# A change to a kernel

A Trainium2 kernel in raw Bass. Each change is traced through the code before it is run; then its result is given, and at the end why.

## The inputs

The reference program's inputs, by name, type and shape:

~~~text
L0_attn_a_x: float32 [16, 256, 128]
L0_attn_a_Wq: float32 [128, 128]
L0_attn_a_bq: float32 [128]
L0_attn_a_Wk: float32 [128, 128]
L0_attn_a_bk: float32 [128]
L0_attn_a_Wv: float32 [128, 128]
L0_attn_a_bv: float32 [128]
L0_attn_a_Wo: float32 [128, 128]
L0_attn_a_bo: float32 [128]
L0_attn_a_rw: float32 [16, 8, 64]
L0_attn_b_Wq: float32 [128, 128]
L0_attn_b_bq: float32 [128]
L0_attn_b_Wk: float32 [128, 128]
L0_attn_b_bk: float32 [128]
L0_attn_b_Wv: float32 [128, 128]
L0_attn_b_bv: float32 [128]
L0_attn_b_Wo: float32 [128, 128]
L0_attn_b_bo: float32 [128]
L0_ffn_wqkv: float32 [2, 128, 1536]
L0_ffn_q_scale: float32 [2, 64]
L0_ffn_k_scale: float32 [2, 64]
L0_ffn_wo: float32 [2, 512, 128]
L0_ffn_ln_g: float32 [2, 128]
L0_ffn_ln_b: float32 [2, 128]
L0_ffn_w1: float32 [2, 128, 682]
L0_ffn_b1: float32 [2, 682]
L0_ffn_w2: float32 [2, 341, 128]
L0_ffn_b2: float32 [2, 128]
~~~

## The kernel

This version passes the check below. Parts that the changes do not touch are left out, as marked.

~~~python
from contextlib import ExitStack
import numpy as np
import concourse.bass as bass
from concourse import mybir
F32 = mybir.dt.float32
F32R = mybir.dt.float32r
BF16 = mybir.dt.bfloat16
ACT = mybir.ActivationFunctionType
ALU = mybir.AluOpType
AX = mybir.AxisListType
P = 128
SEQS, SEQ, DIM = 16, 256, 128
TOK = SEQS * SEQ
PAIR = 2 * SEQ
PAIRS = TOK // PAIR
DEPTH = 2
HEADS, DH, WINDOW = 8, 64, 64
INNER = HEADS * DH
CHUNKS = INNER // P
# ... lines 20 to 25 left out
def rotary_tables():
    half = np.arange(0, DH, 2, dtype=np.float64)
    freq = 1.0 / 10000.0 ** (half / DH)
    t = np.arange(SEQ, dtype=np.float64)
    ang = t[:, None] * freq[None]
    base = (half + 0.4 * DH) / (1.4 * DH)
    scale = base[None] ** ((t - SEQ // 2) / (WINDOW // 2))[:, None]
    two = lambda a: np.concatenate([a, a], 1).T
    cos, sin, scale = two(np.cos(ang)), two(np.sin(ang)), two(scale)
    sign = np.where(np.arange(DH) < DH // 2, -1.0, 1.0)[:, None]
    qk_scale = 8.0
    tabs = [cos * scale * qk_scale, sign * sin * scale * qk_scale, cos / scale, sign * sin / scale]
    return np.stack([np.concatenate([a, a], 0) for a in tabs]).astype(np.float32)
def window_masks():
    i = np.arange(P)[:, None]
    m0 = i - np.arange(P)[None]
    m1 = (P + i) - (WINDOW + np.arange(3 * WINDOW)[None])
    return np.concatenate([np.where((d >= 0) & (d <= WINDOW), 0.0, MASKED) for d in (m0, m1)], 1)
def constants():
    return {
        "c_rot": rotary_tables(),
        "c_mask": window_masks().astype(np.float32),
# ... lines 48 to 53 stand in the diff
        @block.sync
        def _(sp):
            sp.dma_start(K.ident[:], K.d["c_ident"]).then_inc(K.s.const_in, 16)
            sp.dma_start(K.tok[:], K.d["L0_attn_a_x"].rearrange("b (u p) c -> p (b u) c", p=P)).then_inc(K.s.x_in, 16)
            sp.dma_start(K.rot[:], K.d["c_rot"].rearrange("k p t -> p k t")).then_inc(K.s.const_in, 16)
            sp.dma_start(K.rsum[:, 0, 0, 0:P + 192], K.d["c_mask"]).then_inc(K.s.const_in, 16)
            sp.dma_start(K.mean_w[:], K.d["c_mean"]).then_inc(K.s.const_in, 16)
            sp.dma_start(K.head_w[:], K.d["c_head"]).then_inc(K.s.const_in, 16)
            sp.wait_ge(K.s.const_in, 16 * 5)
        @block.gpsimd
        def _(pool):
            for semaphore in K.s.primed:
                pool.sem_inc(semaphore, 1)
            pool.memset(K.eps[:], EPS_LN)
            pool.memset(K.ssb[:], SS_BIAS)
            pool.memset(K.rsb[:], float(20.0 * np.log(2.0)))
        @block.tensor
        def _(pe):
            pe.wait_ge(K.s.const_in, 16 * 5)
            pe.wait_ge(K.s.x_in, 16)
            for j in range(PAIRS):
                if j >= 2:
                    pe.wait_ge(K.s.xt_out, j - 1)
                for q in range(4):
                    mm = pe.transpose(K.proj[j % 2][:, q * P:(q + 1) * P], K.tok[:, 4 * j + q, :], K.ident[:])
                mm.then_inc(K.s.xt_done, 1)
        @block.vector
        def _(dve):
            dve.wait_ge(K.s.const_in, 16 * 5)
            dve.tensor_copy(K.mask[:], K.rsum[:, 0, 0, 0:P + 192])
            dve.tensor_copy(K.identb[:], K.ident[:])
            for j in range(PAIRS):
                dve.wait_ge(K.s.xt_done, j + 1)
                dve.tensor_copy(K.X[:, j * PAIR:(j + 1) * PAIR], K.proj[j % 2][:]).then_inc(K.s.xt_out, 1)
def store_block(nc, K):
    with nc.Block() as block:
        @block.vector
        def _(dve):
            for j in range(PAIRS):
                sl = slice(j * PAIR, (j + 1) * PAIR)
                dve.tensor_tensor(K.X[:, sl], K.X[:, sl], K.Y[:, sl], ALU.add).then_inc(K.s.fin_sum, 1)
            for j in range(PAIRS):
                dve.wait_ge(K.s.fin_t, j + 1)
                dve.tensor_copy(K.tok[:, 4 * j:4 * j + 4, :], K.proj[j % 2][:].rearrange("p (q c) -> p q c", c=P)).then_inc(K.s.fin_out, 1)
        @block.tensor
        def _(pe):
            for j in range(PAIRS):
                pe.wait_ge(K.s.fin_sum, j + 1)
                if j >= 2:
                    pe.wait_ge(K.s.fin_out, j - 1)
                for q in range(4):
                    t0 = j * PAIR + q * P
                    mm = pe.transpose(K.proj[j % 2][:, q * P:(q + 1) * P], K.X[:, t0:t0 + P], K.ident[:])
                mm.then_inc(K.s.fin_t, 1)
        @block.sync
        def _(sp):
            out = K.out.rearrange("b (u p) c -> p (b u) c", p=P)
            for j in range(PAIRS):
                sp.wait_ge(K.s.fin_out, j + 1)
                sp.dma_start(out[:, 4 * j:4 * j + 4, :], K.tok[:, 4 * j:4 * j + 4, :]).then_inc(K.s.stored, 16)
            sp.wait_ge(K.s.stored, 16 * PAIRS)
def norm_block(nc, K, n, add_y=False, shift=False, affine=False, split=False):
    S = K.s
    HALF_RUN = PAIRS // 2
    src = K.Y if shift else K.X
    if shift:
        with nc.Block() as block:
            @block.gpsimd
            def _(pool):
                pool.memset(K.lns[:], 0.0)
    with nc.Block() as block:
        @block.gpsimd
        def _(pool):
            with pool.Fori(0, HALF_RUN) as i:
                g = n * HALF_RUN + i
                for b in range(2):
                    t0 = (i * 2 + b) * PAIR
                    if shift:
                        if b == 0:
                            pool.wait_ge(S.ln_cent, 1 + 2 * g)
                        pool.tensor_copy(K.lns[0:64, b], src[0:64, bass.ds(t0, PAIR)])
                        a = src[64:128, bass.ds(t0, PAIR)].rearrange("p (s t) -> p s t", s=2)
                        o = K.lns[64:128, b].rearrange("p (s t) -> p s t", s=2)
                        pool.tensor_copy(o[:, :, 1:SEQ], a[:, :, 0:SEQ - 1]).then_inc(S.ln_src, 1)
                    elif add_y:
                        if b == 0:
                            pool.wait_ge(S.ln_cent, 1 + 2 * g)
                        pool.tensor_tensor(K.lns[:, b], K.X[:, bass.ds(t0, PAIR)], K.Y[:, bass.ds(t0, PAIR)], ALU.add).then_inc(S.ln_src, 1)
                    else:
                        if b == 0:
                            pool.wait_ge(S.ln_cent, 1 + 2 * g)
                        pool.tensor_copy(K.lns[:, b], K.X[:, bass.ds(t0, PAIR)]).then_inc(S.ln_src, 1)
        @block.tensor
        def _(pe):
            with pe.Fori(0, HALF_RUN) as i:
                g = n * HALF_RUN + i
                for b in range(2):
                    pe.wait_ge(S.ln_src, 2 * g + b + 1)
                    pe.wait_ge(S.ln_cent, 1 + 2 * g + b)
                    pe.matmul(K.proj[b][:], K.mean_w[:], K.lns[:, b], start=True, stop=True).then_inc(S.ln_mean, 1)
                for b in range(2):
                    pe.wait_ge(S.ln_sq, 2 * g + b + 1)
                    pe.matmul(K.sc[b][:], K.mean_w[:], K.lnq[:, b], start=True, stop=True).then_inc(S.ln_var, 1)
        @block.scalar
        def _(act):
            act.preload_act_table_set("natural_log_exp_and_others")
            with act.Fori(0, HALF_RUN) as i:
                g = n * HALF_RUN + i
                for b in range(2):
                    act.wait_ge(S.ln_cent, 1 + 2 * g + b + 1)
                    act.activation(K.lnq[:, b], K.lnd[:, b], ACT.Square).then_inc(S.ln_sq, 1)
                for b in range(2):
                    act.wait_ge(S.ln_var, 2 * g + b + 1)
                    act.activation(K.lnl[:, b], K.sc[b][:], ACT.Ln, bias=K.eps[:]).then_inc(S.ln_log, 1)
                    act.wait_ge(S.ln_log, 2 * g + b + 1)
                    act.activation(K.lnr[:, b], K.lnl[:, b], ACT.Exp, scale=-0.5).then_inc(S.ln_rstd, 1)
        @block.vector
        def _(dve):
            with dve.Fori(0, HALF_RUN) as i:
# ... lines 173 to 180 left out
                for b in range(2):
                    t0 = (i * 2 + b) * PAIR
                    sl = bass.ds(t0, PAIR)
                    dve.wait_ge(S.ln_rstd, 2 * g + b + 1)
                    out = K.lnf[:, b] if (split or affine) else K.Y[:, sl]
                    dve.tensor_tensor(out, K.lnd[:, b], K.lnr[:, b], ALU.mult).then_inc(S.ln_nrm, 1)
                    if affine:
                        dve.wait_ge(S.ln_nrm, 1 + 2 * g + b + 1)
                        dve.tensor_scalar(K.lng[:, b], K.lnf[:, b], K.colp[:, 0:1], K.colp[:, 1:2], ALU.mult, ALU.add).then_inc(S.ln_aff, 1)
                for b in range(2):
                    if split:
                        t0 = (i * 2 + b) * PAIR
                        sl = bass.ds(t0, PAIR)
# ... lines 194 to 198 left out
                        dve.tensor_copy(K.HI[:, sl], val[:, b]).then_inc(S.ln_hi, 1)
                        dve.wait_ge(S.ln_hi, 2 * (K.split_n * HALF_RUN + i) + b + 1)
                        dve.tensor_tensor(K.LO[:, sl], val[:, b], K.HI[:, sl].bitcast(F32), ALU.subtract)
def weights_block(nc, K, l, n):
    S = K.s
# ... lines 204 to 206 left out
    with nc.Block() as block:
        @block.sync
        def _(sp):
# ... lines 210 to 230 left out
            for dst, src in loads:
                sp.dma_start(dst, src).then_inc(S.w_in, 16)
            K.n_loads = len(loads)
        @block.vector
        def _(dve):
# ... lines 236 to 248 left out
            for k in range(2):
# ... lines 250 to 253 left out
                sl = K.wqk_lo[:, 2 * k + 1].rearrange("p (h a d) -> p h a d", a=2, d=32)
# ... lines 255 to 258 left out
UNITS = 3
EXPS_AFTER = (4, 6, 8)
def attention_block(nc, K, n):
    S = K.s
# ... lines 263 to 265 left out
    with nc.Block() as block:
        @block.tensor
        def _(pe):
            with pe.Fori(0, PAIRS) as p:
# ... lines 270 to 275 left out
                for t in range(4):
# ... lines 277 to 280 left out
                    sl = slice(t * P, (t + 1) * P)
                    split_product(K.proj[t % 2][:], (K.hhi[:, sl], K.hlo[:, sl]), (K.wv_hi[:], K.wv_lo[:])).then_inc(S.proj, 1)
                for k in range(CHUNKS + 2):
                    if k < CHUNKS:
                        for j in range(4):
# ... lines 286 to 289 left out
                            sl = slice(k * P, (k + 1) * P)
                            split_product(K.proj[j % 2][:], (K.wqk_hi[:, j, sl], K.wqk_lo[:, j, sl]),
                                          (K.hhi[:], K.hlo[:])).then_inc(S.proj, 1)
                    if 1 <= k <= CHUNKS:
# ... lines 294 to 296 left out
                        for u in range(UNITS):
# ... lines 298 to 300 left out
                            bank = K.sc[x % 2]
                            if u == 0:
                                pe.matmul(bank[:].rearrange("p (a j) -> p a j", a=4), K.identb[:],
                                          K.mask[:, 0:P].unsqueeze(1).broadcast_to([P, 4, P]), start=True, stop=False)
                                for s in range(2):
                                    mm = pe.matmul(bank[:, s * 256:(s + 1) * 256].rearrange("p (e j) -> p e j", e=2),
                                                   K.qrot[:, b, s * SEQ:s * SEQ + P],
                                                   K.kpad[:, b, :, s * SEQ:s * SEQ + P], start=False, stop=(s == 1))
                            else:
# ... lines 310 to 313 left out
                                mm = pe.matmul(out, K.qrot[:, b, s * SEQ + P:(s + 1) * SEQ],
# ... lines 315 to 415 left out
        def _(pool):
            with pool.Fori(0, PAIRS) as p:
                g = n * PAIRS + p
                for k in range(CHUNKS):
                    for j in range(2):
                        pool.wait_ge(S.prod, 1 + 16 * g + 4 * k + 2 * j + 2)
                        pool.tensor_tensor(K.rsum[:, k % 2, j], K.pa[:, k % 2, j], K.pb[:, k % 2, j], ALU.add).then_inc(S.rsum, 1)
        @block.vector
        def _(dve):
            with dve.Fori(0, PAIRS) as p:
# ... lines 426 to 437 left out
                for k in range(CHUNKS + 2):
# ... lines 439 to 448 left out
                    if 1 <= k <= CHUNKS:
                        c = k - 1
                        for u in range(UNITS):
# ... lines 452 to 456 left out
                            else:
                                src = bank[:, 0:384].rearrange("p (e j) -> p e j", e=2)
                                dst = K.nmax[:, c % 2, 4 * (u - 1) + 2:4 * (u - 1) + 4]
# ... lines 460 to 486 left out
def geglu_block(nc, K, n):
    S = K.s
    NM = len(HID_CHUNKS)
    with nc.Block() as block:
        @block.tensor
        def _(pe):
            with pe.Fori(0, PAIRS // 2) as i:
                g = n * (PAIRS // 2) + i
                def down(b, m):
# ... lines 496 to 499 left out
                    mm = pe.matmul(K.ob[:], K.w2[0:hn, m], K.u[0:hn, (3 * b + m) % 2], start=(m == 0), stop=(m == NM - 1))
                    mm.then_inc(S.dn, 1)
                for b in range(2):
                    sl = bass.ds((i * 2 + b) * PAIR, PAIR)
                    for m, (h0, hn) in enumerate(HID_CHUNKS):
                        x = 3 * b + m
                        for side in (1, 0):
                            bank = (K.proj if side else K.sc)[x % 2]
# ... lines 508 to 512 left out
                            pe.matmul(bank[0:hn, :], K.w1_lo[:, lo:lo + hn], K.HI[:, sl], start=False, stop=True).then_inc(S.up, 1)
# ... lines 514 to 517 left out
        def _(act):
            act.preload_act_table_set("gelu_and_others")
            with act.Fori(0, PAIRS // 2) as i:
                g = n * (PAIRS // 2) + i
                for x in range(6):
# ... lines 523 to 527 left out
                    act.activation(K.gl[0:hn, x % 2], K.proj[x % 2][0:hn, :], ACT.Gelu,
                                   bias=K.colb[0:hn, 2 * m + 1:2 * m + 2]).then_inc(S.gl, 1)
        @block.vector
        def _(dve):
            with dve.Fori(0, PAIRS // 2) as i:
                g = n * (PAIRS // 2) + i
                def residual(b):
                    sl = bass.ds((i * 2 + b) * PAIR, PAIR)
                    dve.wait_ge(S.dn, 6 * g + 3 * b + 3)
                    dve.scalar_tensor_tensor(K.Y[:, sl], K.ob[:], K.colp[:, 2:3], K.Y[:, sl], ALU.add, ALU.add).then_inc(S.ff_y, 1)
                for x in range(6):
# ... lines 539 to 542 left out
                    if x >= 2:
                        dve.wait_ge(S.dn, 6 * g + x - 1)
                    dve.scalar_tensor_tensor(K.u[0:hn, x % 2], K.sc[x % 2][0:hn, :], K.colb[0:hn, 2 * m:2 * m + 1],
                                             K.gl[0:hn, x % 2], ALU.add, ALU.mult).then_inc(S.u, 1)
# ... lines 547 to 551 left out
A_M = A_FEAT // P
A_EPS = 1e-6
A_OUT = 2 * A_DK + 2
def linear_attention_block(nc, K, A):
    S = K.s
    d = K.d
    names = ("Wq", "Wk", "Wv", "Wo")
    with nc.Block() as block:
        @block.gpsimd
        def _(pool):
            pool.memset(A.bd[:], 0.0).then_inc(S.a_zero, 1)
            pool.memset(A.kvbd[:], 0.0)
            pool.memset(A.v[:], 1.0)
            pool.memset(A.eps[:], A_EPS)
        @block.sync
        def _(sp):
            for k, name in enumerate(names):
                sp.dma_start(A.w[:, k], d["L0_attn_a_" + name]).then_inc(S.a_in, 16)
            for k, name in enumerate(("bq", "bk", "bo")):
                sp.dma_start(A.b[:, k:k + 1], d["L0_attn_a_" + name].rearrange("(p o) -> p o", o=1)).then_inc(S.a_in, 16)
            sp.dma_start(A.bv[:], d["L0_attn_a_bv"].partition_broadcast(P)).then_inc(S.a_in, 16)
            sp.wait_ge(S.a_zero, 1)
            for h in range(A_HEADS):
                sp.dma_start(A.bd[h * A_DK:(h + 1) * A_DK, h * A_F:(h + 1) * A_F], d["L0_attn_a_rw"][h]).then_inc(S.a_in, 16)
        @block.vector
        def _(dve):
            dve.wait_ge(S.a_in, 16 * (8 + A_HEADS))
            dve.tensor_copy(A.w_hi[:], A.w[:, 0:3]).then_inc(S.a_whi, 1)
            dve.tensor_copy(A.bd_hi[:], A.bd[:]).then_inc(S.a_whi, 1)
            dve.wait_ge(S.a_whi, 2)
            dve.tensor_tensor(A.w_lo[:], A.w[:, 0:3], A.w_hi[:].bitcast(F32), ALU.subtract)
            dve.tensor_tensor(A.bd_lo[:], A.bd[:], A.bd_hi[:].bitcast(F32), ALU.subtract)
    with nc.Block() as block:
        @block.tensor
        def _(pe):
            with pe.Fori(0, PAIRS) as g:
                sl = bass.ds(g * PAIR, PAIR)
# ... lines 589 to 597 left out
                for t in range(4):
                    ts = slice(t * P, (t + 1) * P)
                    mm = split_product(K.sc[0][:, ts], (A.yhi[:, ts], A.ylo[:, ts]), (A.w_hi[:, 2], A.w_lo[:, 2]))
                mm.then_inc(S.a_v, 1)
                def key_values(s):
# ... lines 603 to 608 left out
                    for m in range(A_M):
                        for u in range(2):
                            t = 2 * s + u
                            mm = pe.matmul(K.pt[s][:, m * 17:(m + 1) * 17], A.kp[:, t, m * P:(m + 1) * P], A.v[:, t, m],
                                           start=(u == 0), stop=(u == 1))
                    mm.then_inc(S.a_kv, 1)
                for x in range(8):
                    t, half = x // 2, x % 2
# ... lines 617 to 633 left out
                for s in range(2):
                    bank = (K.ss, K.ob)[s]
                    pe.wait_ge(S.a_on, 1 + 2 * g + s)
                    pe.wait_ge(S.a_bd, 8 * g + 4 * s + 4)
                    for u in range(2):
                        for m in range(A_M):
                            t = 2 * s + u
                            o = u * A_M * A_OUT + m * A_OUT
                            mm = pe.matmul(bank[:, o:o + A_OUT], A.qp[:, m, t * P:(t + 1) * P], A.kvbd[:, s, m],
                                           start=True, stop=True)
                    mm.then_inc(S.a_o, 1)
                pe.wait_ge(S.a_on, 1 + 2 * g + 2)
                for t in range(4):
                    mm = pe.transpose(K.pt[0][:, t * P:(t + 1) * P], A.on[:, t], K.ident[:])
                mm.then_inc(S.a_t, 1)
                pe.wait_ge(S.a_te, 1 + g + 1)
                pe.matmul(K.pt[1][:], A.w[:, 3], A.ot[:], start=True, stop=True).then_inc(S.a_w, 1)
        @block.scalar
        def _(act):
            with act.Fori(0, PAIRS) as g:
                for j in range(2):
# ... lines 655 to 658 left out
                    dst = (A.qhi, A.khi)[j]
                    act.activation(dst[:], K.proj[j][:], ACT.Identity, bias=A.b[:, j:j + 1]).then_inc(S.a_hi, 1)
                for x in range(8):
# ... lines 662 to 664 left out
                    t, half = x // 2, x % 2
                    act.activation(A.kr[:, t, half * 512:(half + 1) * 512], K.sc[(x + 1) % 2][:], ACT.Relu).then_inc(S.a_kr, 1)
                act.wait_ge(S.a_t, 1 + g + 1)
                act.copy(A.ot[:], K.pt[0][:]).then_inc(S.a_te, 1)
        @block.gpsimd
        def _(pool):
            with pool.Fori(0, PAIRS) as g:
                for x in range(8):
                    t, half = x // 2, x % 2
                    hs = slice(half * 512, (half + 1) * 512)
                    pool.wait_ge(S.a_kr, 1 + 8 * g + x + 1)
                    pool.tensor_tensor(A.kp[:, t, hs], A.kr[:, t, hs], A.eps[:].broadcast_to([P, 512]), ALU.add).then_inc(S.a_ke, 1)
        @block.vector
        def _(dve):
            with dve.Fori(0, PAIRS) as g:
                sl = bass.ds(g * PAIR, PAIR)
                dve.wait_ge(S.a_v, 1 + g)
                dve.tensor_copy(A.yhi[:], K.HI[:, sl])
                dve.tensor_copy(A.ylo[:], K.LO[:, sl]).then_inc(S.a_yc, 1)
                for j in range(2):
                    hi, lo = ((A.qhi, A.qlo), (A.khi, A.klo))[j]
                    dve.wait_ge(S.a_hi, 2 * g + j + 1)
                    dve.scalar_tensor_tensor(lo[:], K.proj[j][:], A.b[:, j:j + 1], hi[:].bitcast(F32),
                                             ALU.add, ALU.subtract).then_inc(S.a_lo, 1)
                dve.wait_ge(S.a_v, 1 + g + 1)
                dve.wait_ge(S.a_kv, 1 + 2 * g)
                for t in range(4):
                    ins = dve.tensor_tensor(A.v[:, t, :, 0:16], K.sc[0][:, t * P:(t + 1) * P].rearrange("p (m d) -> p m d", d=16),
                                            A.bv[:].rearrange("p (m d) -> p m d", d=16), ALU.add)
                ins.then_inc(S.a_vb, 1)
                def diagonal(s):
# ... lines 696 to 698 left out
                    kv = K.pt[s][:, 0:A_M * 17].rearrange("p (m d) -> p m d", d=17)
                    for e in range(2):
                        r = slice(64 * e, 64 * e + 64)
                        dve.tensor_copy(A.kvbd[r, s, :, 8 * e:8 * e + 8], kv[r, :, 8 * e:8 * e + 8]).then_inc(S.a_bd, 1)
                        dve.tensor_copy(A.kvbd[r, s, :, 16 + e:17 + e], kv[r, :, 16:17]).then_inc(S.a_bd, 1)
                for m in range(A_M):
# ... lines 705 to 707 left out
                    dve.tensor_scalar(A.qp[:, m], K.proj[m % 2][:], 0.0, A_EPS, ALU.max, ALU.add).then_inc(S.a_qe, 1)
# ... lines 709 to 711 left out
                for s in range(2):
                    bank = (K.ss, K.ob)[s][:, 0:2 * A_M * A_OUT].rearrange("p (a d) -> p a d", d=A_OUT)
                    dve.wait_ge(S.a_o, 1 + 2 * g + s + 1)
                    dve.wait_ge(S.a_rc, 1 + 2 * g + s)
                    dve.tensor_scalar(A.den[:, s].rearrange("p (a e) -> p a e", e=2), bank[:, :, 16:18], A_EPS, None, ALU.add).then_inc(S.a_dn, 1)
                    dve.wait_ge(S.a_dn, 2 * g + s + 1)
                    dve.wait_ge(S.a_on, 1 + 2 * g + s)
                    dve.reciprocal(A.rden[:, s], A.den[:, s]).then_inc(S.a_rc, 1)
# ... lines 720 to 722 left out
                    for e in range(2):
                        ins = dve.tensor_tensor(A.on[:, 2 * s:2 * s + 2].rearrange("p u (m e d) -> p (u m) e d", e=2, d=8)[:, :, e],
                                                bank[:, :, 8 * e:8 * e + 8],
                                                A.rden[:, s].rearrange("p (a e) -> p a e", e=2)[:, :, e:e + 1].broadcast_to([P, 16, 8]), ALU.mult)
                    ins.then_inc(S.a_on, 1)
                dve.wait_ge(S.a_w, g + 1)
# ... lines 729 to 755 stand in the diff
            dve.tensor_tensor(B.w_lo[:], B.w[:, 0:3], B.w_hi[:].bitcast(F32), ALU.subtract)
    with nc.Block() as block:
        @block.tensor
        def _(pe):
            with pe.Fori(0, PAIRS) as g:
                sl = bass.ds(g * PAIR, PAIR)
                for j in range(3):
                    bank = (K.proj[0], K.proj[1], K.sc[0])[j]
                    pe.wait_ge(S.b_full, 1 + 3 * g + j)
                    pe.matmul(bank[:], B.w_hi[:, j], K.HI[:, sl], start=True, stop=False)
                    pe.matmul(bank[:], B.w_hi[:, j], K.LO[:, sl], start=False, stop=False)
                    pe.matmul(bank[:], B.w_lo[:, j], K.HI[:, sl], start=False, stop=True).then_inc(S.b_proj, 1)
        @block.vector
        def _(dve):
            with dve.Fori(0, PAIRS) as g:
                sl = bass.ds(g * PAIR, PAIR)
                for j in range(2):
                    dve.wait_ge(S.b_proj, 3 * g + j + 1)
                    dve.wait_ge(S.b_lo, 1 + 2 * g + j)
                    dve.tensor_scalar(B.full[:, j], K.proj[j][:], B_SCALE, B.bs[:, j:j + 1], ALU.mult, ALU.add).then_inc(S.b_full, 1)
                dve.wait_ge(S.b_proj, 3 * g + 3)
                dve.tensor_scalar(K.Y[:, sl], K.sc[0][:], B.b[:, 2:3], None, ALU.add).then_inc(S.b_full, 1)
        @block.scalar
        def _(act):
            with act.Fori(0, PAIRS) as g:
                for j in range(2):
                    act.wait_ge(S.b_full, 1 + 3 * g + j + 1)
                    act.wait_ge(S.b_out, 1 + 64 * g)
                    act.copy(B.hi[:, j], B.full[:, j]).then_inc(S.b_hi, 1)
        @block.gpsimd
        def _(pool):
            with pool.Fori(0, PAIRS) as g:
                for j in range(2):
                    pool.wait_ge(S.b_hi, 2 * g + j + 1)
                    pool.tensor_tensor(B.lo[:, j], B.full[:, j], B.hi[:, j].bitcast(F32), ALU.subtract).then_inc(S.b_lo, 1)
        @block.sync
        def _(sp):
            with sp.Fori(0, PAIRS) as g:
                sl = bass.ds(g * PAIR, PAIR)
                for j in range(2):
                    sp.wait_ge(S.b_lo, 1 + 2 * g + j + 1)
                    sp.dma_start(B.scr[2 * j, :, sl], B.hi[:, j].bitcast(F32)).then_inc(S.b_out, 16)
                    sp.dma_start(B.scr[2 * j + 1, :, sl], B.lo[:, j].bitcast(F32)).then_inc(S.b_out, 16)
            sp.wait_ge(S.b_out, 1 + 64 * PAIRS)
# ... lines 800 to 932 stand in the diff
        self.x_in = new("x_in")
        self.xt_done = new("xt_done")
        self.xt_out = new("xt_out")
        self.fin_sum = new("fin_sum")
        self.fin_t = new("fin_t")
        self.fin_out = new("fin_out")
# ... lines 939 to 959 left out
        self.scores = new("scores")
        self.mx = new("mx")
        self.ex = new("ex")
        self.ss = new("ss")
# ... lines 964 to 977 left out
        self.dn = new("dn")
# ... lines 979 to 1001 left out
        self.a_w = new("a_w")
        self.a_x = new("a_x")
        self.b_in = new("b_in")
        self.b_whi = new("b_whi")
        self.b_full = new("b_full")
        self.b_proj = new("b_proj")
# ... lines 1008 to 1033 stand in the diff
    with ExitStack() as ctx:
        def sb(name, shape, dt=F32):
            return ctx.enter_context(nc.sbuf_tensor(f"ffn{rep}_" + name, shape, dt))
        K.wqk_hi = sb("wqk_hi", [P, 4, INNER], F32R)
        K.wqk_lo = sb("wqk_lo", [P, 4, INNER], F32R)
        K.wv_hi = sb("wv_hi", [P, INNER], F32R)
        K.wv_lo = sb("wv_lo", [P, INNER], F32R)
        K.w1_hi = sb("w1_hi", [P, 2 * HID], F32R)
        K.w1_lo = sb("w1_lo", [P, 2 * HID], F32R)
        K.wo = sb("wo", [P, CHUNKS, P])
        K.w2 = sb("w2", [P, 3, P])
        K.colb = sb("colb", [P, 6])
        K.cols = sb("cols", [P, 4])
        K.tab = sb("tab", [P, 4, SEQ])
        K.hhi = sb("hhi", [P, PAIR], F32R)
        K.hlo = sb("hlo", [P, PAIR], F32R)
        K.v = sb("v", [P, 4, INNER])
        K.sqb = sb("sqb", [P, 2, PAIR])
        K.lss = sb("lss", [P, 2, PAIR])
        K.qrot = sb("qrot", [P, 2, PAIR])
        K.kpad = sb("kpad", [P, 2, 2, PAIR])
        K.nmax = sb("nmax", [P, 2, 8])
        K.den = sb("den", [P, 2, 8])
        K.rden = sb("rden", [P, 2, 8])
        K.p0 = sb("p0", [P, 2, 4, P])
        K.p1 = sb("p1", [P, 2, 4, SEQ])
        K.ptb = sb("ptb", [P, 2, 3, 4, P])
        K.on = sb("on", [P, 2, 4, P])
        K.ot = sb("ot", [P, CHUNKS, PAIR])
        K.stage = K.v[:].rearrange("p a b -> p (a b)")
        K.stage1 = K.ot[:].rearrange("p a b -> p (a b)")[:, 0:2 * HID]
        with nc.Block() as block:
            @block.gpsimd
            def _(pool):
                pool.memset(K.kpad[:], 0.0)
                pool.memset(K.p1[:], 0.0)
                pool.memset(K.hhi[:].bitcast(F32), 0.0)
                pool.memset(K.hlo[:].bitcast(F32), 0.0)
        with nc.Fori(0, DEPTH) as l:
# ... lines 1073 to 1081 left out
        def sb(name, shape, dt=F32):
            return ctx.enter_context(nc.sbuf_tensor("linear_" + name, shape, dt))
# ... lines 1084 to 1109 left out
def column_attention(nc, K):
    with ExitStack() as ctx:
        def sb(name, shape, dt=F32):
            return ctx.enter_context(nc.sbuf_tensor("column_" + name, shape, dt))
        B = Bag()
        B.w = sb("w", [P, 4, P])
        B.b = sb("b", [P, 4])
        B.bs = sb("bs", [P, 2])
        B.w_hi = sb("w_hi", [P, 3, P], F32R)
        B.w_lo = sb("w_lo", [P, 3, P], F32R)
# ... lines 1120 to 1138 stand in the diff
        K = Bag()
        K.d, K.out = d, out
        K.s = Semaphores(lambda name: ctx.enter_context(nc.semaphore(name)))
        def sb(name, shape, dt=F32):
            return ctx.enter_context(nc.sbuf_tensor(name, shape, dt))
        def ps(name):
            return ctx.enter_context(nc.psum_tensor(name, [P, 512], F32))
        K.X = sb("X", [P, TOK])
        K.Y = sb("Y", [P, TOK])
        K.HI = sb("HI", [P, TOK], F32R)
        K.LO = sb("LO", [P, TOK], F32R)
        K.tok = K.Y[:].rearrange("p (j c) -> p j c", c=P)
        K.ident = sb("ident", [P, P])
        K.identb = sb("identb", [P, P], BF16)
        K.rot = sb("rot", [P, 4, SEQ])
        K.mask = sb("mask", [P, P + 192], BF16)
        K.mean_w = sb("mean_w", [P, P])
        K.head_w = sb("head_w", [P, P])
        K.eps = sb("eps", [P, 1])
        K.ssb = sb("ssb", [P, 1])
        K.rsb = sb("rsb", [P, 1])
        K.colp = sb("colp", [P, 3])
        K.rn = sb("rn", [P, 2, 2, PAIR])
        K.pa = sb("pa", [P, 2, 2, PAIR])
        K.pb = sb("pb", [P, 2, 2, PAIR])
        K.rsum = sb("rsum", [P, 2, 2, PAIR])
        K.lns, K.lnd, K.lnq, K.lnl, K.lnr, K.lnf, K.lng = (
            K.pa[:, 0], K.pa[:, 1], K.pb[:, 0], K.pb[:, 1], K.rsum[:, 0], K.rsum[:, 1], K.rn[:, 0])
        K.gl = K.pa[:, 0]
        K.u = K.pb[:, 0]
        K.proj = [ps("proj0"), ps("proj1")]
        K.sc = [ps("sc0"), ps("sc1")]
        K.pt = [ps("pt0"), ps("pt1")]
        K.ss, K.ob = ps("ss"), ps("ob")
        load_block(nc, K)
        K.split_n = 0
        norm_block(nc, K, 0, split=True)
# ... lines 1176 to 1178 left out
        K.split_n = 1 + DEPTH
# ... lines 1180 to 1184 left out
OUT_SHAPE = (SEQS, SEQ, DIM)
def kernel(**inputs):
# ... lines 1187 to 1189 left out
    arrays = {k: np.ascontiguousarray(v) for k, v in inputs.items()} | constants()
    d = {k: nc.dram_tensor(k, a.shape, mybir.dt.from_np(a.dtype), kind="ExternalInput").ap() for k, a in arrays.items()}
    out = nc.dram_tensor("out", OUT_SHAPE, F32, kind="ExternalOutput").ap()
# ... lines 1193 to 1195 left out
~~~

## The check

Each version is built for the chip and then run in the instruction-level simulator with its race detector on. The run must end, and the outputs must be finite and agree with the reference within bounds. A version can fail by a data race, a semaphore race, a deadlock, NaN or inf, wrong values, a read of memory that it has not written, or a refusal by the build. The simulator fills memory that was never written with NaN and refuses most reads of bytes that still belong to an earlier tile.

## Change 1, to the kernel above

~~~diff
--- before.py
+++ after.py
@@ -48,6 +48,8 @@
         "c_ident": np.eye(P, dtype=np.float32),
         "c_mean": np.full((P, P), 1.0 / DIM, np.float32),
         "c_head": np.kron(np.eye(2), np.ones((DH, DH))).astype(np.float32),
+        "c_sel": np.stack([np.arange(P)[:, None] // 16 + 8 * h == np.arange(P)[None] // 8 for h in range(2)], 1).astype(np.float32),
+        "c_dm": (np.arange(P)[:, None] % 16 == np.arange(16)[None]).astype(np.float32),
     }
 def load_block(nc, K):
     with nc.Block() as block:
@@ -729,27 +731,33 @@
                 dve.scalar_tensor_tensor(K.X[:, sl], K.pt[1][:], A.b[:, 2:3], K.X[:, sl], ALU.add, ALU.add).then_inc(S.a_x, 1)
 B_HEADS, B_G, B_DH = 16, 16, 8
 B_T = SEQ // B_HEADS
-RING = 4
-KH_PIECES = 4
+B_ROWS = 2
+B_RUN = SEQ // B_ROWS
+B_STEP = P // B_ROWS
+B_PER = 4 // B_ROWS
+B_ORDER = (0, 2, 1, 3)
+B_LOADS = 16 * 8 * B_ROWS
 B_SCALE = float(np.float32(1.0 / np.sqrt(DIM)))
 def column_attention_block(nc, K, B):
     S = K.s
     d = K.d
     score_banks = (K.proj[0], K.proj[1], K.sc[0], K.sc[1])
+    row_banks = (K.ss, K.pt[1])
     with nc.Block() as block:
         @block.gpsimd
         def _(pool):
-            pool.memset(B.qs[:].bitcast(F32), 0.0)
-            pool.memset(B.kh[:].bitcast(F32), 0.0)
+            pool.memset(B.rd[:], 0.0)
         @block.sync
         def _(sp):
             for k, name in enumerate(("Wq", "Wk", "Wv", "Wo")):
                 sp.dma_start(B.w[:, k], d["L0_attn_b_" + name]).then_inc(S.b_in, 16)
             for k, name in enumerate(("bq", "bk", "bv", "bo")):
                 sp.dma_start(B.b[:, k:k + 1], d["L0_attn_b_" + name].rearrange("(p o) -> p o", o=1)).then_inc(S.b_in, 16)
+            sp.dma_start(B.sel[:], d["c_sel"]).then_inc(S.b_in, 16)
+            sp.dma_start(B.dm[:], d["c_dm"]).then_inc(S.b_in, 16)
         @block.vector
         def _(dve):
-            dve.wait_ge(S.b_in, 16 * 8)
+            dve.wait_ge(S.b_in, 16 * 10)
             dve.tensor_copy(B.w_hi[:], B.w[:, 0:3]).then_inc(S.b_whi, 1)
             dve.tensor_scalar(B.bs[:], B.b[:, 0:2], B_SCALE, None, ALU.mult)
             dve.wait_ge(S.b_whi, 1)
@@ -800,133 +808,167 @@
     with nc.Block() as block:
         @block.sync
         def _(sp):
-            def load(q, s):
-                for r in range(4):
-                    rows = slice(r * B_DH, (r + 1) * B_DH)
-                    for dst, part in ((B.qs[rows, s], r % 2), (B.ks[rows], 2 + r // 2)):
-                        sp.dma_start(dst.bitcast(F32), B.scr[part, :, bass.ds(q * SEQ, SEQ)].rearrange(
-                            "(g x) t -> x g t", x=B_DH)).then_inc(S.b_ld, 16)
-            sp.dma_start(B.scr[:, :, TOK:TOK + PAIR], B.scr[:, :, 0:PAIR]).then_inc(S.b_wrap, 16)
-            load(0, 0)
-            sp.wait_ge(S.b_kh, KH_PIECES)
-            load(1, 1)
-            sp.wait_ge(S.b_wrap, 16)
-            with sp.Fori(0, PAIRS) as g:
+            def load(q, s, landed):
+                for r in range(B_ROWS):
+                    toks = bass.ds(q * SEQ + r * B_RUN, B_RUN)
+                    for c in range(4):
+                        rows = slice(r * B_STEP + c * B_DH, r * B_STEP + (c + 1) * B_DH)
+                        for dst, part in ((B.qs[rows, s], c % 2), (B.ks[rows, s], 2 + c // 2)):
+                            sp.dma_start(dst.bitcast(F32), B.scr[part, :, toks].rearrange(
+                                "(g x) t -> x g t", x=B_DH)).then_inc(landed, 16)
+            load(0, 0, S.b_ld0)
+            load(1, 1, S.b_ld1)
+            with sp.Fori(0, PAIRS - 1) as i:
                 for s in range(2):
-                    q = 2 * g + s
-                    sp.wait_ge(S.b_rt, q + 1)
-                    sp.dma_start(B.rscr[bass.ds(q, 1)].rearrange("a (e h) n -> (a e h) n", h=2), B.rt).then_inc(S.b_st, 16)
-                    load(q + 2, s)
-            sp.wait_ge(S.b_st, 1 + 16 * SEQS)
-            sp.wait_ge(S.b_ld, 128 * (SEQS + 2))
+                    q = 2 * i + s
+                    sp.wait_ge(S.b_sc, 1 + 16 * q + 16)
+                    load(q + 2, s, (S.b_ld0, S.b_ld1)[s])
+        @block.gpsimd
+        def _(pool):
+            with pool.Fori(0, PAIRS) as half:
+                for s in range(2):
+                    q = 2 * half + s
+                    pool.wait_ge((S.b_ld0, S.b_ld1)[s], B_LOADS * (half + 1))
+                    pool.wait_ge(S.b_sc, 1 + 16 * q)
+                    pool.tensor_copy(B.kh[:, s].rearrange("p a (g t) -> p a g t", t=B_T),
+                                     B.ks[:, s].rearrange("p g (a t) -> p a g t", t=B_T)).then_inc(S.b_kh, 1)
         @block.tensor
         def _(pe):
-            with pe.Fori(0, PAIRS) as g:
-                for s in range(2):
-                    q = 2 * g + s
-                    pe.wait_ge(S.b_kh, KH_PIECES * (q + 1))
-                    def row_sums(e):
-                        pe.wait_ge(S.b_rd, 16 * q + e + 1)
-                        if e == 0 and s == 0:
-                            pe.wait_ge(S.b_rc, 1 + 2 * g)
-                        elif e == 0:
-                            pe.wait_ge(S.b_rc, 1 + 2 * g + 1)
-                        for ah in range(2):
-                            for bt in range(2):
-                                mm = pe.matmul(K.ss[:, 2 * e + ah:2 * e + ah + 1],
-                                               B.E[:, e % RING, bt, ah * P:(ah + 1) * P], B.rd[:, e % RING, bt:bt + 1],
-                                               start=(bt == 0), stop=(bt == 1))
-                        mm.then_inc(S.b_rs, 1)
-                    for e in range(B_HEADS):
-                        es = slice(e * B_T, (e + 1) * B_T)
-                        if e >= RING:
-                            pe.wait_ge(S.b_ex, 1 + 32 * q + 2 * (e - RING + 1))
-                        else:
-                            pe.wait_ge(S.b_ex, 1 + 32 * q)
-                        bank = score_banks[e % RING]
-                        for bt in range(2):
-                            mm = pe.matmul(bank[:, bt * SEQ:(bt + 1) * SEQ],
-                                           B.kh[:, s, e, bt * P:(bt + 1) * P], B.qs[:, s, :, es], start=True, stop=True)
-                        mm.then_inc(S.b_sc, 1)
-                        if e >= RING - 1:
-                            row_sums(e - RING + 1)
-                    for e in range(B_HEADS - RING + 1, B_HEADS):
-                        row_sums(e)
-                    pe.wait_ge(S.b_rc, 1 + q + 1)
-                    pe.transpose(K.pt[0][0:32, 0:P], B.r[:], K.ident[:]).then_inc(S.b_tr, 1)
+            def row_sums(q, s, G):
+                pe.wait_ge(S.b_rd, 4 * q + G + 1)
+                if G == 0 and not (isinstance(q, int) and q == 0):
+                    pe.wait_ge(S.b_rc, q)
+                bank = row_banks[s]
+                for bt in range(2):
+                    for c in B_ORDER:
+                        mm = pe.matmul(bank[32 * c:32 * c + 4, 0:SEQ], B.rd[:, G, c, bt], B.E[:, 4 * (G % 2) + c, bt],
+                                       start=(G == 0 and bt == 0), stop=(G == 3 and bt == 1))
+                mm.then_inc(S.b_rs, 1)
+            def scores(q, s, half, G):
+                if G == 0:
+                    pe.wait_ge((S.b_ld0, S.b_ld1)[s], B_LOADS * (half + 1))
+                    pe.wait_ge(S.b_kh, q + 1)
+                for n, c in enumerate(B_ORDER):
+                    r, at = c // B_PER, c % B_PER * 4 + G
+                    rows = slice(r * B_STEP, r * B_STEP + 4 * B_DH)
+                    pe.wait_ge(S.b_ex, 8 + 32 * q + 8 * G + 2 * n - 6)
+                    for bt in range(2):
+                        mm = pe.matmul(score_banks[c][:, bt * SEQ:(bt + 1) * SEQ],
+                                       B.kh[rows, s, at, bt * P:(bt + 1) * P],
+                                       B.qs[rows, s, :, at * B_T:(at + 1) * B_T], start=True, stop=True)
+                    mm.then_inc(S.b_sc, 1)
+            def turn(q):
+                pe.wait_ge(S.b_rc, 1 + q + 1)
+                pe.wait_ge(S.b_o, 1 + q)
+                for ah in range(2):
+                    mm = pe.transpose(K.pt[0][:, ah * P:(ah + 1) * P], B.r[:, ah * P:(ah + 1) * P], K.ident[:])
+                mm.then_inc(S.b_tr, 1)
+            def spread(q):
+                pe.wait_ge(S.b_z, q + 1)
+                for ah in range(2):
+                    mm = pe.matmul(K.pt[0][:, SEQ:2 * SEQ], B.sel[:, ah], B.z[:, ah], start=(ah == 0), stop=(ah == 1))
+                mm.then_inc(S.b_r, 1)
+            def project(q):
+                pe.wait_ge(S.b_o, 1 + q + 1)
+                pe.wait_ge(S.b_x, 1 + q)
+                pe.matmul(K.ob[:, 0:SEQ], B.w[:, 3], B.o, start=True, stop=True).then_inc(S.b_wo, 1)
+            def sequence(q, s, half, after):
+                scores(q, s, half, 0)
+                if after:
+                    row_sums(q - 1, 1 - s, 3)
+                scores(q, s, half, 1)
+                row_sums(q, s, 0)
+                if after:
+                    turn(q - 1)
+                scores(q, s, half, 2)
+                row_sums(q, s, 1)
+                if after:
+                    spread(q - 1)
+                scores(q, s, half, 3)
+                row_sums(q, s, 2)
+                if after:
+                    project(q - 1)
+            sequence(0, 0, 0, False)
+            with pe.Fori(0, PAIRS - 1) as i:
+                for s in (1, 0):
+                    sequence(2 * i + 2 - s, s, i + 1 - s, True)
+            sequence(SEQS - 1, 1, PAIRS - 1, True)
+            row_sums(SEQS - 1, 1, 3)
+            turn(SEQS - 1)
+            spread(SEQS - 1)
+            project(SEQS - 1)
         @block.vector
         def _(dve):
-            def reorder(q, s, piece):
-                es = slice(piece * B_HEADS // KH_PIECES, (piece + 1) * B_HEADS // KH_PIECES)
-                if piece == 0:
-                    dve.wait_ge(S.b_ld, 128 * (q + 1))
-                dve.tensor_copy(B.kh[0:4 * B_DH, s, es].rearrange("p e (g t) -> p e g t", t=B_T),
-                                B.ks[0:4 * B_DH].rearrange("p g (e t) -> p e g t", t=B_T)[:, es]).then_inc(S.b_kh, 1)
-            for piece in range(KH_PIECES):
-                reorder(0, 0, piece)
-            with dve.Fori(0, PAIRS) as g:
-                for s in range(2):
-                    q = 2 * g + s
-                    def inverse(e):
-                        dve.wait_ge(S.b_ex, 1 + 32 * q + 2 * e + 2)
-                        if e >= RING:
-                            dve.wait_ge(S.b_rs, 16 * q + e - RING + 1)
-                        dve.reciprocal(B.rd[:, e % RING], B.dn[:, e % RING]).then_inc(S.b_rd, 1)
-                    for e in range(B_HEADS):
-                        dve.wait_ge(S.b_sc, 1 + 16 * q + e + 1)
-                        dve.tensor_reduce(B.nm[:, e % RING], score_banks[e % RING][:].rearrange("p (b a) -> p b a", b=2),
-                                          AX.X, ALU.max, negate=True).then_inc(S.b_mx, 1)
-                        if e >= 2:
-                            inverse(e - 2)
-                        if e % 2 == 0 and 4 <= e < 4 + 2 * KH_PIECES:
-                            reorder(q + 1, 1 - s, e // 2 - 2)
-                    inverse(B_HEADS - 2)
-                    inverse(B_HEADS - 1)
-                    dve.wait_ge(S.b_rs, 16 * q + 16)
-                    dve.wait_ge(S.b_tr, 1 + q)
-                    dve.tensor_copy(B.r[:], K.ss[:, 0:32]).then_inc(S.b_rc, 1)
-                    dve.wait_ge(S.b_tr, 1 + q + 1)
-                    dve.wait_ge(S.b_st, 1 + 16 * q)
-                    dve.tensor_copy(B.rt, K.pt[0][0:32, 0:P]).then_inc(S.b_rt, 1)
+            def maxima(q, G):
+                for n, c in enumerate(B_ORDER):
+                    dve.wait_ge(S.b_sc, 1 + 16 * q + 4 * G + n + 1)
+                    dve.tensor_reduce(B.nm[:, 4 * (G % 2) + c], score_banks[c][:].rearrange("p (b a) -> p b a", b=2),
+                                      AX.X, ALU.max, negate=True).then_inc(S.b_mx, 1)
+            def inverses(q, G):
+                dve.wait_ge(S.b_ex, 8 + 32 * q + 8 * G + 8)
+                dve.wait_ge(S.b_rs, 1 + 4 * q + G)
+                dve.reciprocal(B.rd[:, G, :, :, G], B.dn[:, 4 * (G % 2):4 * (G % 2) + 4]).then_inc(S.b_rd, 1)
+            def take(q, s):
+                dve.wait_ge(S.b_rs, 2 + 4 * q + 4)
+                dve.wait_ge(S.b_tr, 1 + q)
+                dve.tensor_copy(B.r[:], row_banks[s][:, 0:SEQ]).then_inc(S.b_rc, 1)
+            def widen(q):
+                dve.wait_ge(S.b_tr, 1 + q + 1)
+                dve.wait_ge(S.b_r, 1 + q)
+                for ah in range(2):
+                    src = K.pt[0][:, ah * P:(ah + 1) * P].rearrange("p (c k) -> p c k", k=32)[:, :, 0:4]
+                    ins = dve.tensor_tensor(B.z[:, ah].rearrange("p (c k t) -> p c k t", c=4, k=4),
+                                            src.unsqueeze(3).broadcast_to([P, 4, 4, B_T]),
+                                            B.dm[:].unsqueeze(1).unsqueeze(1).broadcast_to([P, 4, 4, B_T]), ALU.mult)
+                ins.then_inc(S.b_z, 1)
+            def weigh(q):
+                dve.wait_ge(S.b_r, 1 + q + 1)
+                dve.wait_ge(S.b_wo, 1 + q)
+                dve.tensor_tensor(B.o, K.pt[0][:, SEQ:2 * SEQ], K.Y[:, bass.ds(q * SEQ, SEQ)], ALU.mult).then_inc(S.b_o, 1)
+            def residual(q):
+                sl = bass.ds(q * SEQ, SEQ)
+                dve.wait_ge(S.b_wo, 1 + q + 1)
+                dve.scalar_tensor_tensor(K.X[:, sl], K.ob[:, 0:SEQ], B.b[:, 3:4], K.X[:, sl], ALU.add, ALU.add).then_inc(S.b_x, 1)
+            def sequence(q, s, after):
+                maxima(q, 0)
+                if after:
+                    inverses(q - 1, 3)
+                maxima(q, 1)
+                inverses(q, 0)
+                if after:
+                    take(q - 1, 1 - s)
+                maxima(q, 2)
+                inverses(q, 1)
+                if after:
+                    widen(q - 1)
+                maxima(q, 3)
+                inverses(q, 2)
+                if after:
+                    weigh(q - 1)
+                    residual(q - 1)
+            sequence(0, 0, False)
+            with dve.Fori(0, PAIRS - 1) as i:
+                for s in (1, 0):
+                    sequence(2 * i + 2 - s, s, True)
+            sequence(SEQS - 1, 1, True)
+            inverses(SEQS - 1, 3)
+            take(SEQS - 1, 1)
+            widen(SEQS - 1)
+            weigh(SEQS - 1)
+            residual(SEQS - 1)
         @block.scalar
         def _(act):
             act.preload_act_table_set("exp_and_others")
-            with act.Fori(0, PAIRS) as g:
-                for s in range(2):
-                    q = 2 * g + s
-                    for e in range(B_HEADS):
-                        act.wait_ge(S.b_mx, 16 * q + e + 1)
-                        if e >= RING:
-                            act.wait_ge(S.b_rs, 16 * q + e - RING + 1)
+            with act.Fori(0, SEQS) as q:
+                for G in range(4):
+                    for n, c in enumerate(B_ORDER):
+                        slot = 4 * (G % 2) + c
+                        act.wait_ge(S.b_mx, 16 * q + 4 * G + n + 1)
+                        if n == 0:
+                            act.wait_ge(S.b_rs, 1 + 4 * q + G)
                         for bt in range(2):
-                            act.activation(B.E[:, e % RING, bt], score_banks[e % RING][:, bt * SEQ:(bt + 1) * SEQ], ACT.Exp,
-                                           bias=B.nm[:, e % RING, bt:bt + 1], accum_out=B.dn[:, e % RING, bt:bt + 1]).then_inc(S.b_ex, 1)
-    with nc.Block() as block:
-        @block.sync
-        def _(sp):
-            src = B.rscr.rearrange("q (e h) (k t) -> (h k) q e t", h=2, t=B_T)
-            for gr in range(B_G):
-                sp.dma_start(B.R[gr * B_DH:(gr + 1) * B_DH].rearrange("p (a t) -> p a t", t=B_T),
-                             src[gr].rearrange("q e t -> (q e) t").partition_broadcast(B_DH)).then_inc(S.b_r, 16)
-        @block.gpsimd
-        def _(pool):
-            pool.wait_ge(S.b_r, 16 * B_G)
-            with pool.Fori(0, PAIRS) as g:
-                sl = bass.ds(g * PAIR, PAIR)
-                pool.wait_ge(S.b_wo, 1 + g)
-                pool.tensor_tensor(B.o, B.R[:, sl], K.Y[:, sl], ALU.mult).then_inc(S.b_o, 1)
-        @block.tensor
-        def _(pe):
-            with pe.Fori(0, PAIRS) as g:
-                pe.wait_ge(S.b_o, g + 1)
-                pe.wait_ge(S.b_x, 1 + g)
-                pe.matmul(K.ob[:], B.w[:, 3], B.o, start=True, stop=True).then_inc(S.b_wo, 1)
-        @block.vector
-        def _(dve):
-            with dve.Fori(0, PAIRS) as g:
-                sl = bass.ds(g * PAIR, PAIR)
-                dve.wait_ge(S.b_wo, 1 + g + 1)
-                dve.scalar_tensor_tensor(K.X[:, sl], K.ob[:], B.b[:, 3:4], K.X[:, sl], ALU.add, ALU.add).then_inc(S.b_x, 1)
+                            act.activation(B.E[:, slot, bt], score_banks[c][:, bt * SEQ:(bt + 1) * SEQ], ACT.Exp,
+                                           bias=B.nm[:, slot, bt:bt + 1], accum_out=B.dn[:, slot, bt:bt + 1]).then_inc(S.b_ex, 1)
 class Semaphores:
     def __init__(self, new):
         self.const_in = new("const_in")
@@ -1008,26 +1050,26 @@
         self.b_lo = new("b_lo")
         self.b_hi = new("b_hi")
         self.b_out = new("b_out")
-        self.b_ld = new("b_ld")
-        self.b_wrap = new("b_wrap")
-        self.b_kh = new("b_kh")
+        self.b_ld0 = new("b_ld0")
+        self.b_ld1 = new("b_ld1")
         self.b_sc = new("b_sc")
         self.b_ex = new("b_ex")
         self.b_rd = new("b_rd")
         self.b_rc = new("b_rc")
         self.b_rs = new("b_rs")
+        self.b_kh = new("b_kh")
         self.b_tr = new("b_tr")
         self.b_mx = new("b_mx")
-        self.b_st = new("b_st")
-        self.b_rt = new("b_rt")
         self.b_r = new("b_r")
+        self.b_z = new("b_z")
         self.b_o = new("b_o")
         self.b_wo = new("b_wo")
         self.b_x = new("b_x")
         self.primed = (self.ln_cent, self.ln_nrm, self.prod, self.proj, self.ln_ss, self.pt_act, self.pt_dve,
                        self.y_upd, self.ff_y, self.a_qe, self.a_kr, self.a_te, self.a_x, self.a_on, self.a_kp,
                        self.a_qp, self.a_kv, self.a_v, self.a_o, self.a_rc, self.a_t, self.b_full, self.b_lo,
-                       self.b_out, self.b_sc, self.b_ex, self.b_rc, self.b_tr, self.b_st, self.b_wo, self.b_x)
+                       self.b_out, self.b_sc, self.b_rc, self.b_tr, self.b_wo, self.b_x, self.b_r, self.b_o,
+                       self.b_rs, self.b_rs) + 8 * (self.b_ex,)
 class Bag:
     pass
 def ffn(nc, K, rep):
@@ -1120,19 +1162,19 @@
         B.full = sb("full", [P, 2, PAIR])
         B.hi = sb("hi", [P, 2, PAIR], F32R)
         B.lo = sb("lo", [P, 2, PAIR], F32R)
-        B.qs = sb("qs", [P, 2, B_G, SEQ], F32R)
-        B.ks = sb("ks", [P, B_G, SEQ], F32R)
-        B.kh = sb("kh", [P, 2, B_HEADS, SEQ], F32R)
-        B.E = sb("E", [P, RING, 2, SEQ])
-        B.nm = sb("nm", [P, RING, 2])
-        B.dn = sb("dn", [P, RING, 2])
-        B.rd = sb("rd", [P, RING, 2])
-        B.r = sb("r", [P, 32])
-        B.rt = B.full[0:32, 1, 0:P]
-        B.o = B.full[:, 0]
-        B.R = K.HI[:].bitcast(F32)
-        B.scr = nc.dram_tensor("qk_parts", [4, P, TOK + PAIR], F32, kind="Internal").ap()
-        B.rscr = nc.dram_tensor("row_sums", [SEQS, 2 * B_HEADS, P], F32, kind="Internal").ap()
+        B.qs = sb("qs", [P, 2, B_G, B_RUN], F32R)
+        B.ks = sb("ks", [P, 2, B_G, B_RUN], F32R)
+        B.kh = sb("kh", [P, 2, B_RUN // B_T, SEQ], F32R)
+        B.E = sb("E", [P, 8, 2, SEQ])
+        B.nm = sb("nm", [P, 8, 2])
+        B.dn = sb("dn", [P, 8, 2])
+        B.rd = sb("rd", [P, 4, 4, 2, 4])
+        B.r = sb("r", [P, SEQ])
+        B.z = sb("z", [P, 2, SEQ])
+        B.sel = sb("sel", [P, 2, P])
+        B.dm = sb("dm", [P, B_T])
+        B.o = B.full[:, 0, 0:SEQ]
+        B.scr = nc.dram_tensor("qk_parts", [4, P, TOK], F32, kind="Internal").ap()
         column_attention_block(nc, K, B)
 def build(nc, d, out):
     with ExitStack() as ctx:
~~~

### Trace

1. The hunks in order.
   - Constants gain `c_sel` [128,2,128] and `c_dm` [128,16].
   - The setup block swaps two memsets for one of `B.rd`, adds two DMAs, and raises the wait to 16*10.
   - The score block is rewritten: 2-slot `qs/ks/kh`, eight `E/nm/dn` slots, `rd` [P,4,4,2,4], banks proj/sc (scores), ss and pt1 (row sums), pt0 and ob.
   - The separate final block and the DRAM row-sum scratch go.
   - Semaphores: `b_ld0/1` and `b_z` are new; `b_r` and `b_o` are now primed at 1, `b_rs` at 2, `b_ex` at 8.
   - Buffers are resized.

2. Constants and setup. Four weights, four biases and two tables make ten DMAs, which matches `16 * 10`. In `p//16 + 8*h == m//8` the arithmetic binds before the comparison, so the stack on axis 1 is [128,2,128]. Both fit their tiles. `B.rd` is zeroed in a block that ends before any use.

3. Loads. Each `load` makes 2*4*2 = 16 DMAs, so 256 increments = `B_LOADS`. Slot 0 takes q=0 at 256 and q=2 at 512. Can a later load meet an earlier wait? `load(q + 2)` follows `wait_ge(S.b_sc, 1 + 16 * q + 16)`, after all of q's scores, and those waited for 256*(half+1). No two loads share a semaphore in flight. The loop covers q=2..15. Scratch reads stay inside TOK, and the preceding block's sync waits for `1 + 64 * PAIRS`.

4. Pool copy. Old `kh` was memset and the copy took 32 rows; now `B.kh[:, s]` takes all 128 rows of `B.ks[:, s]`. Loads write rows 0-31 and 64-95 only. Are rows 32-63 and 96-127 never-written bytes? Score matmuls slice `r * B_STEP : r * B_STEP + 4 * B_DH`, so garbage there cannot reach a product. What the copy reads is whatever earlier tensors left. Assuming sequential placement, `ks` begins near 33 KiB past the scoped base; the ffn scope has `hhi`, `hlo`, `v` and `sqb` around there, with `hhi/hlo` memset over all partitions. The call order is left out, though `ffn{rep}` and `split_n = 1 + DEPTH` suggest one ffn precedes. This stays a residual risk, with no effect on values.

5. `kh` reuse. Pool at q waits `1 + 16 * q`, so q-1's scores are complete and the slot's q-2 readers too. PE waits `b_kh >= q+1`. At q=0, 1 is primed.

6. Scores. Let k=16q+4G+n. The wait is 8+2k-6; bank c was last read by exp k-4, whose end gives 8+2(k-3), the same number. k=0 needs 2 and k=3 needs 8, all primed. k=255 needs 512, met by exp 251. For c=3, G=1: r=1, at=5, rows 64..95, token block 8+5=13=4c+G. The K=32 row starts 0 and 64 are legal. Different row tiles of one tiling mode writing one bank quadrant with no order between them would collide, but here banks 0 and 1 always use row 0, and banks 2 and 3 row 64.

7. ACT and maxima. For group K=4q+G, ACT waits `b_rs >= 1+K`: two primes plus K-1 row sums, so group K-2, the prior E-slot user, is finished. `dn` has the same guard. `nm` overwritten at K was read by exp K-2; the score wait already demands exp K-1 of the same n.

8. Reciprocals and row sums. `inverses` waits 8+8(K+1) on `b_ex`, which is all eight exps of the group. `rd[:, G]` was last read by K-4, covered by `1 + 4 * q + G`. Only column G is ever nonzero, so four accumulated G groups fill four distinct rows. Each `start` clears one quadrant of its bank, c differing by quadrant; no other PE write touches that bank before G=3. Output starts 0/32/64/96 are column-tile positions.

9. Bank turnover. Row sums at q wait `b_rc >= q`: prime plus takes 0..q-2, so `take(q-2)` of this bank is complete. q=2 needs 2, given by take(0). `take` waits 2+4q+4 = all four groups. `take` reads all partitions while rows 4..31 of each quadrant are not written here. Is that uninitialised PSUM? Linear attention writes `pt[1][:]` wholly and ss columns 0..287 on 128 partitions (2*8*18, if A_M is 8). The Trainium skill's PSUM page says the start flag clears bits, not data, so finite stale rows remain. Transposing gives columns which `[:, :, 0:4]` drops.

10. pt0. `turn(q)` waits `b_o >= 1+q`, hence weigh(q-1) has read the bank. `spread(q)` waits for widen(q). `weigh` waits `b_r >= q+2`; widen's `1+q` protects `z` from the previous spread. The ordering holds.

11. Algebra. pt0[p,32c+k] is the sum for a=128ah+p, e=4c+k. `z` column 16e+t keeps it only where p%16=t; `sel` sends group 8ah+p//16 to channels m//8. That matches the old (h,k) mapping. The `widen` source has three free dims with one PSUM input, legal on VectorE. B.o and ob are guarded by `b_wo >= 1+q` and `b_x >= 1+q`.

12. Deadlock. At q=1: PE runs scores(1,0), row_sums(0,3), scores(1,1), row_sums(1,0), turn(0). DVE runs maxima 0, inverses(0,3), maxima 1, inverses(1,0), take(0). Then widen precedes spread, weigh precedes project, project precedes residual. Loop: s=1 gives q=2i+1, half=i; s=0 gives q=2i+2, half=i+1; the last is q=14, then 15 and the tail in the same order. No cycle appears.

13. Space. `qs`, `ks`, `kh` and `E` are 16 KiB each, where the old `qs` and `kh` were 32. The total falls.

14. Forecast. Every counter matches its reuse. The riskiest accesses are the full-partition copy from `ks` and the full read of the row banks; the latter is closed by `pe.matmul(K.pt[1][:], ...)` and the ss writes, and the former is confined by the 32-row matmul slices. A pass is expected, with reads of unwritten memory the main alternative.

Verdict before the run: it passes the check (chance of passing: 77 in 100).

### Result

The version read memory that it had not written, or went out of bounds.

~~~text
RuntimeError: Attempt to read data for sbuf tensor column_ks (id: 83) accessed memory that's potentially conflicting with
  - ffn0_hhi (line 1078, 
~~~

## Trying a fix

Step 4 found this: `column_ks`, id 83, is `B.ks`, whose unloaded rows the Pool copy reads. `ffn0_hhi` and line 1078 belong to the conflict entry, where the message is cut. Zeroing `B.ks` in the setup block covers both slots and keeps the full-partition copy.

~~~diff
--- before.py
+++ after.py
@@ -748,4 +748,5 @@
         def _(pool):
             pool.memset(B.rd[:], 0.0)
+            pool.memset(B.ks[:].bitcast(F32), 0.0)
         @block.sync
         def _(sp):
~~~

The memset writes every partition of both `B.ks` slots before the block with the loads begins, so `column_ks` owns all bytes that the copy reads. No tensor, wait or count changes. The Q and K matmuls slice only loaded rows, so `B.qs` needs no fill. The remaining risk is a fault hidden behind the first read, chiefly `take` reading rows of `K.ss` and `K.pt[1]` that the row sums leave alone; earlier full-partition matmuls likely left finite data there. Chance of passing: 83 in 100.

The patched version passed the check.

The pass confirms that filling `B.ks` removes the refusal and that the unwritten rows of the row-sum banks do not fail the check; the patched version was not run on a chip. The patch cures the fault by initialising the rows and gives up no overlap inside the score block, only one more setup memset. Two copies limited to rows 0-31 and 64-95, with `b_kh` raised only once both are done, should mend it at the read instead; that form was not run.

## Why change 1 failed

The deciding rule is the check's: most reads of bytes that still belong to an earlier tile are refused, a Pool copy's among them, whatever later becomes of the data. In the passing kernel `B.ks[0:4 * B_DH]` confined the copy to loaded rows, and `pool.memset(B.kh[:].bitcast(F32), 0.0)` zeroed the rest of its destination.

On a chip only the checker's objection remains, by the code: score matmuls take `r * B_STEP : r * B_STEP + 4 * B_DH` of `kh` and `qs`, which are exactly the loaded rows. A chip was not run.

The trace in hindsight. Step 4 found the place and weighed it too lightly. It saw which rows the loads fill and that the copy takes more, then called this "a residual risk, with no effect on values". The assumption was that harmless data makes a legal read. The printed row slices against `B.ks[:, s]` settle that such rows exist, on every schedule. No call order was needed: without an earlier owner the rows would be unwritten.

Its offset stands: the printed column tiles before `ks` sum to 33,816 bytes, about 33 KiB.

Step 14 repeats the error by offering the matmul slices as what confines the copy; they limit what is consumed, not what Pool reads. The counter arithmetic in steps 3 and 5 to 10 recounts correctly, and the patched version showed no second fault.

To carry over. When a change widens an on-chip copy to rows that its loads do not fill, check that every row read was written under that tensor's name, even if no later matmul uses it.
